# A change to a kernel

A Trainium2 kernel in Tile. Each change is traced through the code before it is run; then its result is given, and at the end why.

## The kernel

This version passes the check below. Parts that the changes do not touch are left out, as marked.

~~~python
import concourse.bass as bass
import concourse.tile as tile
from concourse import mybir
from concourse.masks import make_identity
F32 = mybir.dt.float32
I32 = mybir.dt.int32
AF = mybir.ActivationFunctionType
ALU = mybir.AluOpType
AX = mybir.AxisListType
PSUM = bass.MemoryType.PSUM
DRAM = bass.MemoryType.DRAM
C = 128
RW = C + 2
HW = 56
L = HW * HW
TT = 112
TPI = L // TT
E = 8
FF = 512
KF = FF // 128
GT = 4
DI = 256
DS = 16
DR = 8
DC = 4
XR = DR + 2 * DS
SB = 2
NQ1 = 7
ROWS1 = HW // NQ1
CH1 = L // NQ1
TPC1 = CH1 // TT
POOL_C = (0, 4, 6, 7, 12, 15)
HD = 64
NB0 = 4
TS = 62
TR = 10
def tile_kernel(tc: tile.TileContext, a: dict, out: bass.AP):
    nc = tc.nc
    N = a["x"].shape[0]
    T = N * L
    CAP = int(1.25 * T / E)
    ZR = E * CAP
    COLS = N * TPI
    QB = COLS // 128
    assert CAP % TT == 0
    x_d = a["x"].rearrange("n c h w -> n c (h w)")
    out_d = out.rearrange("n c h w -> n c (h w)")
    with (
        tc.tile_pool(name="dram", bufs=1, space=DRAM) as dram,
        tc.tile_pool(name="dram2", bufs=3, space=DRAM) as dram2,
        tc.tile_pool(name="const", bufs=1) as const,
    ):
        buf_d = dram.tile([E * CAP, RW], F32, name="buf_d")
        res_d = dram.tile([T, C], F32, name="res_d")
        zero = const.tile([TT, 1, RW], F32, name="zero")
        nc.gpsimd.memset(zero, 0.0)
        nc.gpsimd.memset(zero[:, :, C + 1].bitcast(I32), T)
        ident = const.tile([128, 128], F32, name="ident")
        make_identity(nc, ident)
        mean_w = const.tile([128, 128], F32, name="mean_w")
        nc.vector.memset(mean_w, 1.0 / C)
        perm = const.tile([TT, TT], F32, name="perm")
        nc.vector.memset(perm, 0.0)
        for k in (HW - 1, 3 * HW - 1):
            nc.gpsimd.affine_select(
                out=perm, in_=perm, compare_op=ALU.not_equal, fill=1.0, base=-k, pattern=[[1, TT]],
                channel_multiplier=1,
            )
        eps5 = const.tile([128, 1], F32, name="eps5")
        nc.vector.memset(eps5, 1e-5)
        eps6 = const.tile([128, 1], F32, name="eps6")
        nc.vector.memset(eps6, 1e-6)
        def column(v, name):
            t = const.tile([v.shape[0], 1], F32, name=name)
            nc.sync.dma_start(out=t, in_=v.unsqueeze(1))
            return t
        routed = tc.tile_pool(name="route", bufs=1)
        route = routed.__enter__()
        picks = [route.tile([TT, COLS], F32, name=f"pick{k}") for k in range(2)]
        less = route.tile([TT, COLS], F32, name="less")
        first = route.tile([TT, E], F32, name="first")
        for e in range(E):
            nc.vector.memset(first[:, e : e + 1], float(E - e))
        NP = HW // 2
        with (
            tc.tile_pool(name="w1", bufs=1) as wp,
            tc.tile_pool(name="c1", bufs=2) as cp,
            tc.tile_pool(name="pc1", bufs=3, space=PSUM) as pconv,
            tc.tile_pool(name="pi1", bufs=2, space=PSUM) as pin,
            tc.tile_pool(name="po1", bufs=2, space=PSUM) as pot,
            tc.tile_pool(name="pl1", bufs=1, space=PSUM) as plg,
        ):
            wg = wp.tile([C, E], F32, name="wg")
            nc.sync.dma_start(out=wg, in_=a["L0_conv_Wg"])
            def rows(v, n, name):
                t = wp.tile([TT, n], F32, name=name)
                nc.sync.dma_start(out=t, in_=v.partition_broadcast(TT))
                return t
            bg = rows(a["L0_conv_bg"], E, "bg")
            dwb = rows(a["L0_conv_dw_bias"], C, "dwb")
            lng = rows(a["L0_conv_ln_gamma"], C, "lng0")
            lnb = rows(a["L0_conv_ln_beta"], C, "lnb0")
            taps_d = dram.tile([C, TR * TS], F32, name="taps_d")
            toep_d = dram.tile([TT, C, 8, HW], F32, name="toep_d")
            slots2 = [wp.tile([TT, C, NB0 * (NP + 1)], F32, name=f"xc{i}") for i in range(2)]
            xt = wp.tile([C, (HW + 2) * HW], F32, name="xt")
            nc.gpsimd.memset(xt, 0.0)
            taps = xt[:, : TR * TS].rearrange("c (y x) -> c y x", x=TS)
            dwk = a["L0_conv_dw_kernel"].rearrange("c o h w -> (c o) h w")
            for y in range(7):
                nc.sync.dma_start(out=taps[:, 7 - y, 52:59], in_=dwk[:, y, :])
            nc.sync.dma_start(out=taps_d, in_=xt[:, : TR * TS])
            nc.gpsimd.memset(xt[:, :HW], 0.0)
            def fill(b, i):
                n = b * NB0 + i
                nc.sync.dma_start(out=xt[:, HW : HW + L], in_=x_d[n])
                for j0 in range(0, NP + 1, 4):
                    w = min(4, NP + 1 - j0)
                    p = pin.tile([TT, 4, C], F32, name="p_in")
                    for j in range(w):
                        nc.tensor.transpose(p[:, j, :], xt[:, (j0 + j) * TT : (j0 + j + 1) * TT], ident)
                    o = i * (NP + 1) + j0
                    nc.scalar.copy(slots2[b % 2][:, :, o : o + w], p[:, :w, :].rearrange("p j c -> p c j"))
            def conv(b, c0):
                tp = []
                for c in range(c0, c0 + 4, 2):
                    t = cp.tile([TT, 2, 8, HW], F32, name="toep", bufs=5)
                    if b == 0:
                        raw = cp.tile([TT, 2, 8, TS], F32, name="raw", tag="xa", bufs=3)
                        for r in range(2):
                            nc.sync.dma_start(
                                out=raw[r * HW : (r + 1) * HW].rearrange("k c y x -> k c (y x)"),
                                in_=bass.AP(
                                    tensor=taps_d.tensor, offset=c * TR * TS + (1 - r) * TS,
                                    ap=[[1, HW], [TR * TS, 2], [1, 8 * TS]],
                                ),
                            )
                        nc.scalar.copy(t, raw[:, :, :, :HW])
                        nc.gpsimd.dma_start(out=toep_d[:, c : c + 2], in_=t)
                    else:
                        nc.sync.dma_start(out=t, in_=toep_d[:, c : c + 2])
                    tp.append(t)
                s4 = slots2[b % 2][:, c0 : c0 + 4, :].rearrange("p c (i j) -> p c i j", i=NB0)
                pc = pconv.tile([TT, 4, NB0, NP], F32, name="pc")
                for c in range(4):
                    for k, o in enumerate((1, 2, 0, 3)):
                        lo, hi = max(0, 1 - o), min(NP, NP + 2 - o)
                        nc.tensor.matmul(
                            pc[:, c, :, lo:hi], lhsT=tp[c // 2][:, c % 2, 6 - 2 * o : 8 - 2 * o, :],
                            rhs=s4[:, c, :, lo + o - 1 : hi + o - 1], start=k == 0, stop=k == 3,
                        )
                nc.vector.tensor_tensor(
                    s4[:, :, :, :NP].rearrange("p c i j -> p c i j"), pc,
                    dwb[:, c0 : c0 + 4].unsqueeze(2).unsqueeze(3).to_broadcast([TT, 4, NB0, NP]), ALU.add,
                )
            def norm(b, i, q):
# ... lines 157 to 159 left out
                st = cp.tile([TT, w, 6], F32, name="st")
                mv = cp.tile([TT, w, 2], F32, name="mv")
# ... lines 162 to 165 left out
                rs = cp.tile([TT, w], F32, name="rs")
                nc.scalar.activation(rs, mv[:, :, 1], AF.Sqrt, bias=eps6[:TT])
                nc.vector.reciprocal(rs, rs)
                nm = cp.tile([TT, w], F32, name="nm")
                nc.vector.scalar_tensor_tensor(nm, mv[:, :, 0], -1.0, rs, ALU.mult, ALU.mult)
                xa = cp.tile([TT, 2 * 8 * TS], F32, name="xa", bufs=3)[:, : w * C].rearrange("p (j c) -> p j c", c=C)
                for j in range(w):
                    nc.scalar.activation(
                        xa[:, j, :], xv[:, :, j], AF.Identity, bias=nm[:, j : j + 1], scale=rs[:, j : j + 1]
                    )
                nc.gpsimd.tensor_tensor(xa, xa, lng.unsqueeze(1).to_broadcast([TT, w, C]), ALU.mult)
                nc.gpsimd.tensor_tensor(xa, xa, lnb.unsqueeze(1).to_broadcast([TT, w, C]), ALU.add)
                col = (b * NB0 + i) * TPI + q * w
                nc.sync.dma_start(
                    out=res_d[col * TT : (col + w) * TT, :].rearrange("(k p) c -> p k c", p=TT), in_=xa
                )
                pl = plg.tile([TT, w, E], F32, name="p_lg")
                for j0 in range(0, w, 4):
                    g = min(4, w - j0)
                    p = pot.tile([C, 4, TT], F32, name="p_xa")
                    for j in range(g):
                        nc.tensor.transpose(p[:, j, :], xa[:, j0 + j, :], ident[:TT, :TT])
                    xc = cp.tile([C, 4, TT], F32, name="xc_lg")
                    nc.scalar.copy(xc[:, :g, :], p[:, :g, :])
                    for j in range(g):
                        nc.tensor.matmul(pl[:, j0 + j, :], lhsT=xc[:, j, :], rhs=wg, start=True, stop=True)
                if i == 0 and q == 0:
                    lgs[b] = cp.tile([TT, NB0 * TPI, E], F32, name="lg")
                o = i * TPI + q * w
                nc.vector.tensor_tensor(lgs[b][:, o : o + w, :], pl, bg.unsqueeze(1).to_broadcast([TT, w, E]), ALU.add)
            def top2(b):
                n = NB0 * TPI
                big = [TT, n, E]
                cols = slice(b * n, (b + 1) * n)
                lg = lgs.pop(b)
                oh = cp.tile(big, F32, name="oh", bufs=1)
                first_b = first.unsqueeze(1).to_broadcast(big)
                v = cp.tile([TT, 2, n], F32, name="v", bufs=1)
                for k in range(2):
                    nc.vector.tensor_reduce(v[:, k, :], lg, AX.X, ALU.max)
                    nc.vector.tensor_tensor(oh, lg, v[:, k, :].unsqueeze(2).to_broadcast(big), ALU.is_equal)
                    nc.vector.tensor_tensor(oh, oh, first_b, ALU.mult)
                    nc.vector.tensor_reduce(picks[k][:, cols], oh, AX.X, ALU.max)
                    if k == 0:
                        nc.vector.tensor_tensor(
                            oh, first_b, picks[k][:, cols].unsqueeze(2).to_broadcast(big), ALU.is_equal
                        )
                        nc.vector.scalar_tensor_tensor(lg, oh, -3.0e38, lg, ALU.mult, ALU.add)
                nc.vector.tensor_tensor(less[:, cols], v[:, 1, :], v[:, 0, :], ALU.subtract)
            NB = N // NB0
            lgs = {}
            for i in range(NB0):
                fill(0, i)
            for b in range(NB + 1):
                work = []
                for i in range(NB0):
                    if b > 0:
                        work += [(norm, b - 1, i, q) for q in range(4)]
                    if b + 1 < NB:
                        work.append((fill, b + 1, i))
                if b > 0:
                    work.append((top2, b - 1))
                for k in range(C // 4):
                    if b < NB:
                        conv(b, 4 * k)
                    for w in work[k * len(work) // 32 : (k + 1) * len(work) // 32]:
                        w[0](*w[1:])
        buf_t = buf_d.rearrange("(k p) c -> p k c", p=TT)
        for k in range(0, E * CAP // TT, 80):
            nc.sync.dma_start(out=buf_t[:, k : k + 80, :], in_=zero.to_broadcast([TT, 80, RW]))
        with (
            tc.tile_pool(name="rt", bufs=1) as rt,
            tc.tile_pool(name="rs", bufs=2) as rs,
            tc.tile_pool(name="rp", bufs=2, space=PSUM) as rp,
        ):
            ones_tt = rt.tile([TT, TT], F32, name="ones_tt")
            nc.vector.memset(ones_tt, 1.0)
            before = rt.tile([TT, TT], F32, name="before")
            nc.gpsimd.affine_select(
                out=before, in_=ones_tt, compare_op=ALU.is_gt, fill=0.0, base=0,
                pattern=[[1, TT]], channel_multiplier=-1,
            )
            pb = rp.tile([TT, TT], F32, name="p_before", tag="tot")
            nc.tensor.matmul(pb, lhsT=before, rhs=perm, start=True, stop=True)
            half = rt.tile([TT, TT], F32, name="half")
            nc.vector.tensor_copy(half, pb)
            pb = rp.tile([TT, TT], F32, name="p_before", tag="tot")
            nc.tensor.matmul(pb, lhsT=half, rhs=perm, start=True, stop=True)
            nc.vector.tensor_copy(before, pb)
            ones_row = rt.tile([TT, COLS], F32, name="ones_row")
            nc.vector.memset(ones_row, 1.0)
            slots = [route.tile([128, QB, TT], I32, name=f"slot{k}") for k in range(2)]
            gates = [route.tile([128, QB, TT], F32, name=f"gate{k}") for k in range(2)]
            key = rt.tile([TT, E, COLS], F32, name="key")
            m = rt.tile([TT, COLS], F32, name="m")
            w0 = rt.tile([TT, COLS], F32, name="w0")
            w1 = rt.tile([TT, COLS], F32, name="w1")
            nc.scalar.activation(w1, less, AF.Exp)
            nc.vector.tensor_scalar_add(w0, w1, 1.0)
            nc.vector.reciprocal(w0, w0)
            nc.vector.tensor_tensor(w1, w1, w0, ALU.mult)
            nc.vector.tensor_scalar_max(m, w0, 0.5)
            for e in range(E):
                second = rs.tile([TT, COLS], F32, name="second")
                for k, t in enumerate((key[:, e, :], second)):
                    nc.vector.scalar_tensor_tensor(t, picks[k], float(E - e), m, ALU.is_equal, ALU.mult)
                nc.vector.scalar_tensor_tensor(key[:, e, :], key[:, e, :], -0.5, second, ALU.add, ALU.add)
            cnt = rt.tile([TT, E], F32, name="cnt")
            def totals():
                p = rp.tile([TT, E], F32, name="p_tot", tag="tot")
                nc.tensor.matmul(p, lhsT=ones_tt, rhs=cnt, start=True, stop=True)
                return p
            EV = E // 2
            thr = rt.tile([TT, E], F32, name="thr")
            cand = rt.tile([TT, E], F32, name="cand")
            odd = rt.tile([TT, E], F32, name="odd")
            step = rt.tile([TT, E], F32, name="step")
            need = rt.tile([TT, E], F32, name="need")
            nc.vector.memset(need[:, :EV], float(CAP))
            nc.vector.memset(need[:, EV:], float(2 * CAP - T))
            nc.vector.memset(thr, 0.0)
            def count(lim, op, shift):
                nc.vector.tensor_scalar(odd[:, EV:], lim[:, EV:], -(2.0**25), shift, ALU.mult, ALU.add)
                for e in range(EV, E):
                    sign = rs.tile([TT, COLS], F32, name="sign")
                    nc.scalar.activation(
                        sign, key[:, e, :], AF.Sign, bias=odd[:, e : e + 1], scale=2.0**25,
                        accum_out=cnt[:, e : e + 1],
                    )
                for e in range(EV):
                    junk = rs.tile([TT, COLS], F32, name="junk")
                    nc.vector.tensor_scalar(
                        junk, key[:, e, :], lim[:, e : e + 1], None, op, ALU.add, accum_out=cnt[:, e : e + 1]
                    )
            for b in range(1, 25):
                nc.vector.tensor_scalar_add(cand, thr, 2.0**-b)
                count(cand, ALU.is_ge, 1.0)
                nc.vector.tensor_tensor(step, totals(), need, ALU.is_ge)
                nc.vector.scalar_tensor_tensor(thr, step, 2.0**-b, thr, ALU.mult, ALU.add)
            count(thr, ALU.is_gt, -1.0)
            room = rt.tile([TT, E], F32, name="room")
            p = totals()
            nc.vector.tensor_scalar(room[:, :EV], p[:, :EV], -1.0, float(CAP), ALU.mult, ALU.add)
            nc.vector.tensor_scalar(room[:, EV:], p[:, EV:], -0.5, float(CAP - T // 2), ALU.mult, ALU.add)
            PB = min(448, COLS)
            NB = COLS // PB
            assert NB * PB == COLS and NB <= 2
            tots = [[rt.tile([TT, 1 + COLS], F32, name=f"tot{k}_{i}") for i in range(2)] for k in range(2)]
            for k in range(2):
                for i in range(2):
                    nc.vector.memset(tots[k][i][:, 0:1], 0.0)
            masks = [dict() for e in range(E)]
            def mask(e):
                for k, op in enumerate((ALU.is_gt, ALU.is_equal)):
                    t = masks[e][k] = rs.tile([TT, COLS], F32, name=f"mask{k}")
                    nc.vector.tensor_scalar(t, key[:, e, :], thr[:, e : e + 1], None, op)
                    pin = masks[e]["in", k] = rp.tile([TT, NB, 512], F32, name=f"p_in{k}", bufs=1)
                    pall = rp.tile([TT, NB, 512], F32, name="p_all", bufs=1)
                    for j in range(NB):
                        mj = t[:, j * PB : (j + 1) * PB]
                        nc.tensor.matmul(pall[:, j, :PB], lhsT=ones_tt, rhs=mj, start=True, stop=True)
                        nc.tensor.matmul(pin[:, j, :PB], lhsT=before, rhs=mj, start=True, stop=True)
                    nc.scalar.copy(
                        tots[k][e % 2][:, 1:].rearrange("p (j t) -> p j t", j=NB), pall[:, :, :PB]
                    )
            sl = [rt.tile([TT, COLS], F32, name=f"sl{k}") for k in range(2)]
            for k in range(2):
                nc.vector.memset(sl[k], 0.0)
            mask(0)
            for e in range(E):
                if e + 1 < E:
                    mask(e + 1)
                gt, eq = masks[e][0], masks[e][1]
                rk = []
                for k in range(2):
                    r = rs.tile([TT, COLS], F32, name=f"rk{k}")
                    nc.vector.tensor_tensor_scan(r, ones_row, tots[k][e % 2][:, :COLS], 0.0, ALU.mult, ALU.add)
                    rv = r.rearrange("p (j t) -> p j t", j=NB)
                    nc.vector.tensor_tensor(rv, masks[e]["in", k][:, :, :PB], rv, ALU.add)
                    rk.append(r)
                lim = room[:, e : e + 1]
                nc.vector.scalar_tensor_tensor(eq, rk[1], lim, eq, ALU.is_lt, ALU.mult)
                nc.vector.tensor_tensor(gt, gt, eq, ALU.add)
                nc.vector.scalar_tensor_tensor(rk[0], rk[1], lim, rk[0], ALU.min, ALU.add)
                nc.vector.scalar_tensor_tensor(rk[0], rk[0], float(e * CAP - ZR), gt, ALU.add, ALU.mult)
                nc.vector.scalar_tensor_tensor(eq, picks[0], float(E - e), rk[0], ALU.is_equal, ALU.mult)
                nc.vector.tensor_tensor(sl[0], sl[0], eq, ALU.add)
                nc.vector.tensor_tensor(sl[1], sl[1], rk[0], ALU.add)
            nc.vector.tensor_tensor(sl[1], sl[1], sl[0], ALU.subtract)
            for k in range(2):
                nc.vector.tensor_scalar_add(sl[k], sl[k], float(ZR))
            for k, w in enumerate((w0, w1)):
                nc.vector.scalar_tensor_tensor(w, sl[k], float(ZR), w, ALU.is_lt, ALU.mult)
            for q in range(QB):
                for k, w in enumerate((w0, w1)):
                    p = rp.tile([128, 2, TT], F32, name="p_turn", tag="tot")
                    for i, v in enumerate((sl[k], w)):
                        nc.tensor.transpose(p[:, i, :], v[:, q * 128 : (q + 1) * 128], ident[:TT, :TT])
                    nc.vector.tensor_copy(slots[k][:, q, :], p[:, 0, :])
                    nc.scalar.copy(gates[k][:, q, :], p[:, 1, :])
        def apart(i, group):
            inst = i.ins
            tc.declare_no_dep(inst, group=group, reason="the rows differ")
            tc.add_to_no_dep_group(group, inst)
        with tc.tile_pool(name="dispc", bufs=1) as dc, tc.tile_pool(name="disp", bufs=3) as dp:
            backs = []
            for k in range(2):
                bi = dc.tile([128, QB, TT], I32, name=f"bi{k}")
                nc.gpsimd.iota(bi, pattern=[[128 * TT, QB], [1, TT]], base=0, channel_multiplier=TT)
                backs.append(bi)
            last = nc.gpsimd.to_reg(ZR - 1)
            XT = 28
            res_b = res_d[:T, :].rearrange("(q j p) c -> q j p c", j=128, p=TT)
            for q in range(QB):
                for p0 in range(0, TT, XT):
                    for k in range(2):
                        ps = slice(p0, p0 + XT)
                        xg = dp.tile([128, XT, RW], F32, name=f"xg{k}")
                        nc.sync.dma_start(out=xg[:, :, :C], in_=res_b[q, :, ps, :])
                        nc.vector.tensor_copy(xg[:, :, C], gates[k][:, q, ps])
                        nc.vector.tensor_copy(xg[:, :, C + 1].bitcast(I32), backs[k][:, q, ps])
                        for j in range(XT):
                            apart(nc.gpsimd.indirect_dma_start(
                                out=buf_d[:, :],
                                out_offset=bass.IndirectOffsetOnAxis(ap=slots[k][:, q, p0 + j : p0 + j + 1], axis=0),
                                in_=xg[:, j, :], in_offset=None, bounds_check=last, oob_is_err=False,
                            ), "scatter")
        routed.__exit__(None, None, None)
        with (
            tc.tile_pool(name="ew", bufs=2) as ew,
            tc.tile_pool(name="eb", bufs=3) as eb,
            tc.tile_pool(name="ept", bufs=2, space=PSUM) as ept,
            tc.tile_pool(name="eph", bufs=3, space=PSUM) as eph,
            tc.tile_pool(name="epy", bufs=2, space=PSUM) as epy,
        ):
            lsr = ew.tile([128, C], F32, name="lsr", bufs=1)
            nc.sync.dma_start(
                out=lsr, in_=a["L0_conv_layer_scale"].rearrange("c a b -> (c a b)").partition_broadcast(128)
            )
            todo = []
            def products(e, tiles, xb, xc, w1t, w2t, b1t, b2t):
                rows = sum(tiles)
                hh = eb.tile([128, KF, GT * 128], F32, name="hh")
                for k in range(KF):
                    ph = eph.tile([128, GT * 128], F32, name="ph")
                    nc.tensor.matmul(
                        ph[:, :rows], lhsT=w1t[:, k * 128 : (k + 1) * 128], rhs=xc[:, :rows], start=True, stop=True
                    )
                    nc.scalar.activation(hh[:, k, :rows], ph[:, :rows], AF.Gelu, bias=b1t[:, k : k + 1])
                py = epy.tile([128, GT, C], F32, name="py")
                for j, n in enumerate(tiles):
                    for k in range(KF):
                        nc.tensor.matmul(
                            py[:n, j, :], lhsT=hh[:, k, j * 128 : j * 128 + n], rhs=w2t[:, k, :],
                            start=k == 0, stop=k == KF - 1,
                        )
                ys = eb.tile([128, GT, C], F32, name="ys", bufs=6)
                for j, m, n in wholes(tiles):
                    nc.vector.tensor_tensor(
                        ys[:n, j:m, :], py[:n, j:m, :], b2t[:n].unsqueeze(1).to_broadcast([n, m - j, C]), ALU.add
                    )
                    nc.vector.tensor_tensor(
                        ys[:n, j:m, :], ys[:n, j:m, :], xb[:n, j:m, C : C + 1].to_broadcast([n, m - j, C]), ALU.mult
                    )
                for j, n in enumerate(tiles):
                    apart(nc.gpsimd.indirect_dma_start(
                        out=res_d[:, :],
                        out_offset=bass.IndirectOffsetOnAxis(ap=xb[:n, j, C + 1 : C + 2].bitcast(I32), axis=0),
                        in_=ys[:n, j, :], in_offset=None, bounds_check=last, oob_is_err=False, compute_op=ALU.add,
                    ), f"back{e}")
            def wholes(tiles):
                runs = []
                for j, n in enumerate(tiles):
                    if runs and runs[-1][2] == n:
                        runs[-1][1] = j + 1
                    else:
                        runs.append([j, j + 1, n])
                return runs
            last = nc.gpsimd.to_reg(T - 1)
            for e in range(E):
                w1t = ew.tile([C, FF], F32, name="w1t")
                nc.sync.dma_start(out=w1t, in_=a["L0_conv_W1"][e])
                w2t = ew.tile([128, KF, C], F32, name="w2t")
                nc.sync.dma_start(out=w2t, in_=a["L0_conv_W2"][e].rearrange("(k p) d -> p k d", p=128))
                b1t = ew.tile([128, KF], F32, name="b1t")
                nc.sync.dma_start(out=b1t, in_=a["L0_conv_b1"][e].rearrange("(k p) -> p k", p=128))
                nc.vector.tensor_tensor(w2t, w2t, lsr.unsqueeze(1).to_broadcast([128, KF, C]), ALU.mult)
                b2t = ew.tile([128, C], F32, name="b2t")
                nc.sync.dma_start(out=b2t, in_=a["L0_conv_b2"][e].partition_broadcast(128))
                nc.vector.tensor_tensor(b2t, b2t, lsr, ALU.mult)
                for i0 in range(0, CAP, GT * 128):
                    rows = min(GT * 128, CAP - i0)
                    tiles = [min(128, rows - j) for j in range(0, rows, 128)]
                    xb = eb.tile([128, GT, RW], F32, name="xb", bufs=10)
                    for j, m, n in wholes(tiles):
                        r0 = e * CAP + i0 + j * 128
                        nc.sync.dma_start(
                            out=xb[:n, j:m, :],
                            in_=buf_d[r0 : r0 + (m - j) * n, :].rearrange("(k p) c -> p k c", p=n),
                        )
                    pt = ept.tile([C, GT * 128], F32, name="ept")
                    for j, n in enumerate(tiles):
                        nc.tensor.transpose(pt[:, j * 128 : j * 128 + n], xb[:n, j, :C], ident[:n, :n])
                    xc = eb.tile([C, GT * 128], F32, name="xc")
                    nc.scalar.copy(xc[:, :rows], pt[:, :rows])
                    if todo:
                        products(*todo.pop())
                    todo.append((e, tiles, xb, xc, w1t, w2t, b1t, b2t))
            products(*todo.pop())
        with (
            tc.tile_pool(name="w3", bufs=1) as wp,
            tc.tile_pool(name="p3", bufs=2, space=PSUM) as pmm,
        ):
            def mm_tile(name):
                return pmm.tile([128, 512], F32, name=name, tag="mm")
            def load(v, shape, name, pool=wp):
                t = pool.tile(shape, F32, name=name)
                nc.sync.dma_start(out=t, in_=v)
                return t
            def halves(v, name, pool=wp):
                return load(v.rearrange("(h p) -> p h", p=128), [128, 2], name, pool)
            cv1t = load(a["cv1_wT"], [C, C], "cv1t")
            cv1b = column(a["L1_conv_cv1_b"], "cv1b")
            def turned(v, t):
                for h in range(2):
                    nc.sync.dma_start(
                        out=t[h * HD : (h + 1) * HD],
                        in_=v[h * 128 : (h + 1) * 128].rearrange("(r d) k -> d r k", r=2),
                    )
            xpt = wp.tile([128, 2, XR], F32, name="xpt")
# ... lines 496 to 499 left out
            c1b3 = wp.tile([128, 2, 1], F32, name="c1b")
# ... lines 501 to 503 left out
            aneg = wp.tile([128, 2, DS], F32, name="aneg")
# ... lines 505 to 516 left out
            bnt = wp.tile([128, 2, 2], F32, name="bnt")
            for k in range(2):
                for r in range(2):
                    for j, v in enumerate((bbi, bsc)):
                        nc.scalar.copy(bnt[k * HD : (k + 1) * HD, r, j : j + 1], v[r * HD : (r + 1) * HD, :])
            wk = wp.tile([C, DC, DI], F32, name="wk")
            wz = wp.tile([C, DI], F32, name="wz")
            wo = wp.tile([128, 2, C], F32, name="wo")
            dd = wp.tile([128, 2, 128], F32, name="dd")
            dwd = wp.tile([C, 9, C], F32, name="dwd1")
            cv1c = wp.tile([C, C], F32, name="cv1c")
            cv1cb = wp.tile([C, 1], F32, name="cv1cb")
            zb = wp.tile([128, 2], F32, name="zb")
            early = wp.tile([DC - 1, DI], F32, name="early")
            with tc.tile_pool(name="w3t", bufs=1) as wt:
# ... lines 532 to 534 left out
                dcol = wt.tile([128, 2, 1], F32, name="dcol")
# ... lines 536 to 538 left out
                row = wt.tile([C, 1], F32, name="row")
                nc.vector.tensor_reduce(row, cv1t, AX.X, ALU.add)
                nc.vector.tensor_scalar_mul(row, row, -1.0 / C)
                nc.vector.tensor_scalar(cv1c, cv1t, row, None, ALU.add)
                p = mm_tile("p_mb")
                nc.tensor.matmul(p[:, 0:1], lhsT=mean_w, rhs=cv1b, start=True, stop=True)
                nc.vector.tensor_tensor(cv1cb, cv1b, p[:, 0:1], ALU.subtract)
                gb = wt.tile([128, 2, C], F32, name="gb")
                nc.sync.dma_start(out=gb[:, 0, :], in_=a["L1_conv_ln_g"].partition_broadcast(128))
                nc.sync.dma_start(out=gb[:, 1, :], in_=a["L1_conv_ln_b"].partition_broadcast(128))
                inp = wt.tile([128, 4, C], F32, name="inp")
# ... lines 550 to 553 left out
                junk = wt.tile([128, 4, C], F32, name="junk")
                wb = wt.tile([128, 4], F32, name="wb")
                nc.vector.tensor_tensor(junk, inp, gb[:, 1:2, :].to_broadcast([128, 4, C]), ALU.mult)
                nc.vector.tensor_reduce(wb, junk, AX.X, ALU.add)
                nc.vector.tensor_tensor(inp, inp, gb[:, 0:1, :].to_broadcast([128, 4, C]), ALU.mult)
                wm = wt.tile([128, 4], F32, name="wm")
                nc.vector.tensor_reduce(wm, inp, AX.X, ALU.add)
                nc.vector.tensor_scalar_mul(wm, wm, 1.0 / C)
                nc.vector.tensor_tensor(inp, inp, wm.unsqueeze(2).to_broadcast([128, 4, C]), ALU.subtract)
                nc.vector.tensor_copy(zb, wb[:, 2:4])
                c1w = wt.tile([128, 2, DC], F32, name="c1w")
                turned(a["L1_conv_conv1d_w"].rearrange("i o k -> i (o k)"), c1w)
                miss = wt.tile([128, 2, DC], F32, name="miss")
                nc.vector.tensor_tensor(miss, c1w, wb[:, 0:2].unsqueeze(2).to_broadcast([128, 2, DC]), ALU.mult)
                for k in range(1, DC):
                    nc.vector.tensor_tensor(miss[:, :, k], miss[:, :, k], miss[:, :, k - 1], ALU.add)
                nc.vector.tensor_tensor(c1b, c1b, miss[:, :, DC - 1], ALU.add)
                p = mm_tile("p_ms")
                for h in range(2):
# ... lines 573 to 576 left out
                    nc.tensor.transpose(p[: DC - 1, h * 128 : (h + 1) * 128], junk[:, h, : DC - 1], ident)
                nc.scalar.copy(early, p[: DC - 1, :DI])
                for k in range(DC + 1):
                    p = mm_tile("p_wk")
                    for h in range(2):
                        if k < DC:
                            s = wt.tile([128, C], F32, name="inx_s", bufs=2)
# ... lines 584 to 586 left out
                        nc.tensor.transpose(p[:, h * 128 : (h + 1) * 128], s, ident)
                    nc.scalar.copy(wk[:, k, :] if k < DC else wz, p[:, :DI])
                cvgt = load(a["cv2_wT"][C:, :], [C, C], "cvgt", wt)
                wop = load(a["L1_conv_out_proj_w"], [C, DI], "wop", wt)
                p = mm_tile("p_wo")
                for h in range(2):
# ... lines 593 to 595 left out
                    )
                nc.scalar.copy(wo.rearrange("p h c -> p (h c)"), p[:, :DI])
            layer1(locals())
def layer1(s):
# ... lines 600 to 603 left out
    G = N * NQ1
# ... lines 605 to 607 left out
    with (
        tc.tile_pool(name="l1", bufs=1) as one,
        tc.tile_pool(name="l2", bufs=2) as two,
        tc.tile_pool(name="l3", bufs=3) as three,
        tc.tile_pool(name="pda", bufs=1, space=PSUM) as pda,
        tc.tile_pool(name="py3", bufs=1, space=PSUM) as pyp,
    ):
        dts = [one.tile([128, 2, W1], F32, name=f"dt{i}") for i in range(2)]
        for t in dts:
            nc.vector.memset(t[:, :, 0:1], 1e30)
        das = [pda.tile([128, 1024], F32, name=f"da{i}")[:, 512 - W1 : 512 + W1] for i in range(2)]
        dbs = [one.tile([128, 2 * W1], F32, name=f"db{i}") for i in range(DS)]
        dbv = [t.rearrange("p (h t) -> p h t", h=2) for t in dbs]
        for t in dbv:
            nc.gpsimd.memset(t[:, :, 0:1], 0.0)
        zeros3 = one.tile([128, DC - 1], F32, name="zeros")
        nc.vector.memset(zeros3, 0.0)
        zeros = zeros3[:, :2]
        half3 = one.tile([TT, TPC1], F32, name="half3")
        nc.vector.memset(half3, 1.5)
        xhs = [one.tile([C, ROWS1 + 2, HW + 2], F32, name=f"xh{i}") for i in range(3)]
        for t in xhs:
            nc.vector.memset(t, 0.0)
        def fetch(g):
            n, q = divmod(g, NQ1)
            d = st[g]
            t0 = n * L + q * CH1
            d["x1"] = three.tile([C, CH1], F32, name="x1", bufs=5)
            nc.sync.dma_start(out=d["x1"], in_=x_d[n, :, q * CH1 : (q + 1) * CH1])
            d["yg"] = two.tile([TT, TPC1, C], F32, name="yg")
            nc.sync.dma_start(
                out=d["yg"], in_=res_d[t0 : t0 + CH1, :].rearrange("(j p) c -> p j c", p=TT)
            )
        def moe_pe(g):
            d = st[g]
            yg = d.pop("yg")
            d["p_moe"] = p = mm_tile("p_moe")
            nc.tensor.matmul(p[:, :CH1], lhsT=ident, rhs=d["x1"], start=True, stop=False)
            for j in range(TPC1):
                nc.tensor.matmul(
                    p[:, j * TT : (j + 1) * TT], lhsT=yg[:, j, :], rhs=perm, start=False, stop=j == TPC1 - 1
                )
        def moe_act(g):
            d = st[g]
            nc.scalar.copy(d["x1"], d.pop("p_moe")[:, :CH1])
        def cv1_pe(g, name, w):
            d = st[g]
            d[name] = p = mm_tile(name)
            nc.tensor.matmul(p[:, :CH1], lhsT=s[w], rhs=d["x1"], start=True, stop=True)
        def cv1_act(g):
            n, q = divmod(g, NQ1)
            d = st[g]
            xh = d["xh"] = xhs[g % 3]
            nc.scalar.activation(
                xh[:, 1 : ROWS1 + 1, 1 : HW + 1], d.pop("p_cv1")[:, :CH1].rearrange("p (r w) -> p r w", w=HW),
                AF.Identity, bias=s["cv1b"],
            )
        def edges_act(g):
            n, q = divmod(g, NQ1)
            xh = st[g]["xh"]
            if q > 0:
                last = st[g - 1]["xh"]
                nc.scalar.copy(last[:, ROWS1 + 1, 1 : HW + 1], xh[:, 1, 1 : HW + 1])
                nc.scalar.copy(xh[:, 0, 1 : HW + 1], last[:, ROWS1, 1 : HW + 1])
            else:
                nc.gpsimd.memset(xh[:, 0, 1 : HW + 1], 0.0)
            if q == NQ1 - 1:
                nc.gpsimd.memset(xh[:, ROWS1 + 1, 1 : HW + 1], 0.0)
        def sq_act(g):
            d = st[g]
            sq = d["sq"] = one.tile([C, CH1], F32, name="sq")
            nc.scalar.activation(sq, d.pop("p_cvc")[:, :CH1], AF.Square, bias=s["cv1cb"])
        def var_pe(g):
            d = st[g]
            sq = d.pop("sq")
            d["p_var"] = p = mm_tile("p_var")
            for j in range(TPC1):
                nc.tensor.matmul(
                    p[:TT, j : j + 1], lhsT=sq[:, j * TT : (j + 1) * TT], rhs=mean_w[:, 0:1], start=True, stop=True
                )
        def rstd_act(g):
            d = st[g]
            d["v"] = two.tile([TT, TPC1], F32, name="v")
            nc.scalar.activation(d["v"], d.pop("p_var")[:TT, :TPC1], AF.Identity, bias=eps5[:TT])
            d["r"] = two.tile([TT, TPC1], F32, name="r")
            nc.scalar.activation(d["r"], d["v"], AF.Ln)
            nc.scalar.activation(d["r"], d["r"], AF.Exp, scale=-0.5)
        def rstd_pool(g):
            d = st[g]
            v, r = d.pop("v"), d["r"]
            w = two.tile([TT, TPC1], F32, name="rw")
            nc.gpsimd.tensor_tensor(w, r, r, ALU.mult)
            nc.gpsimd.tensor_tensor(w, w, v, ALU.mult)
            nc.gpsimd.tensor_scalar(w, w, -0.5, 1.5, ALU.mult, ALU.add)
            nc.gpsimd.tensor_tensor(r, r, w, ALU.mult)
        def bc_pe(g):
            d = st[g]
            r = d.pop("r")
            d["p_bc"] = p = mm_tile("p_bc")
            for j in range(TPC1):
                nc.tensor.matmul(
                    p[:, j * TT : (j + 1) * TT], lhsT=r[:, j : j + 1].to_broadcast([TT, 128]),
                    rhs=ident[:TT, :TT], start=True, stop=True,
                )
        def te_dve(g):
            d = st[g]
            te = d["te"] = two.tile([C, DC - 1 + CH1], F32, name="te")
            nc.vector.tensor_tensor(
                te[:, DC - 1 :].rearrange("p (r w) -> p r w", w=HW), d["xh"][:, 1 : ROWS1 + 1, 1 : HW + 1],
                d.pop("p_bc")[:, :CH1].rearrange("p (r w) -> p r w", w=HW), ALU.mult,
            )
        def te_act(g):
            last = zeros3 if g % NQ1 == 0 else st[g - 1]["te"][:, CH1:]
            nc.scalar.copy(st[g]["te"][:, : DC - 1], last)
        def xm_pe(g, h):
            d = st[g]
# ... lines 724 to 731 left out
            if first:
                nc.tensor.matmul(
                    p[:, : DC - 1], lhsT=s["early"][:, hs], rhs=ident[: DC - 1, : DC - 1], start=False, stop=True
                )
        def silus(g):
            if g < G:
                d = st[g]
                xm = d["xm"] = two.tile([128, 2, CH1], F32, name="xm")
                zs = d["zs"] = three.tile([128, 2, CH1], F32, name="zs")
# ... lines 741 to 759 left out
        def px_pe(g):
            d = st[g]
            d["p_x"] = p = mm_tile("p_x")
            for h in range(2):
                nc.tensor.matmul(
                    p[:XR, :CH1], lhsT=s["xpt"][:, h, :], rhs=d["xm"][:, h, :], start=h == 0, stop=h == 1
                )
        def px_act(g):
            d = st[g]
            xd = d["xd"] = two.tile([XR, CH1], F32, name="xd")
            nc.scalar.copy(xd, d.pop("p_x")[:XR, :CH1])
            bc_d = d["bc_d"] = s["dram2"].tile([XR, CH1], F32, name="bc_d")
            nc.sync.dma_start(out=bc_d[DR:, :], in_=xd[DR:, :])
        def dt_pe(g, h):
            d = st[g]
            d[f"p_dt{h}"] = p = mm_tile("p_dt")
            nc.tensor.matmul(
                p[:, :CH1], lhsT=s["dtt"][:, h * 128 : (h + 1) * 128], rhs=d["xd"][:DR, :], start=True, stop=True
            )
        def sp_abs(g, h):
            d = st[g]
            if h == 0:
                for name in ("e", "m"):
                    d[name] = one.tile([128, 2, CH1], F32, name=f"sp_{name}")
            p = d.pop(f"p_dt{h}")[:, :CH1]
            b = s["dtb"][:, h : h + 1]
            nc.scalar.activation(d["e"][:, h, :], p, AF.Abs, bias=b)
            nc.scalar.activation(d["m"][:, h, :], p, AF.Relu, bias=b)
        def sp_exp(g):
            d = st[g]
            nc.scalar.activation(d["e"], d["e"], AF.Exp, scale=-1.0)
        def sp_one(g):
            d = st[g]
            d["u"] = one.tile([128, 2, CH1], F32, name="sp_u")
            nc.scalar.add(d["u"], d["e"], 1.0)
        def sp_w(g):
            d = st[g]
            d["w"] = one.tile([128, 2, CH1], F32, name="sp_w")
            nc.scalar.activation(d["w"], d["u"], AF.Identity, bias=1.0, scale=-1.0)
        def sp_ln(g):
            d = st[g]
            nc.scalar.activation(d["u"], d["u"], AF.Ln)
        def sp_pe(g, names):
            d = st[g]
            for name in names:
                if name == "w":
                    d["p_sp"] = [mm_tile("p_sp") for r in range(2)]
                tiles(d["p_sp"], lambda rs, h: ident[rs, rs], d.pop(name), name == "w", name == "u")
        def sp_act(g, r):
            d = st[g]
            if r == 0:
                d["dt"] = dts[g % 2]
            nc.scalar.copy(d["dt"][:, r, 1:], d["p_sp"][r][:, :CH1])
        def du_pool(g):
            d = st[g]
            d["du"] = two.tile([128, 2, W1], F32, name="du")[:, :, 1:]
            nc.gpsimd.tensor_tensor(d["du"], d["dt"][:, :, 1:], d["xm"], ALU.mult)
        def lt_pe(g, ts):
            d = st[g]
            if ts[0] == 0:
                d["p_l"] = [mm_tile("p_l") for r in range(2)]
            R = ROWS1 // 2
            for t in ts:
                dy, dx = divmod(t, 3)
                for r in range(2):
                    rs = slice(r * HD, (r + 1) * HD)
                    for k in range(2):
                        nc.tensor.matmul(
                            d["p_l"][r][k * HD : (k + 1) * HD, : CH1 // 2], lhsT=s["dwd"][rs, t, rs],
                            rhs=d["xh"][rs, dy + k * R : dy + (k + 1) * R, dx : dx + HW], start=t == 0, stop=t == 8,
                        )
        def lt_act(g, r):
            d = st[g]
            if r == 0:
                d["lt"] = two.tile([C, CH1], F32, name="lt")
            lt, p = d["lt"], d["p_l"][r]
            rs = slice(r * HD, (r + 1) * HD)
            for k in range(2):
                ks = slice(k * HD, (k + 1) * HD)
                nc.scalar.activation(
                    lt[rs, k * CH1 // 2 : (k + 1) * CH1 // 2], p[ks, : CH1 // 2], AF.Identity,
                    bias=s["bnt"][ks, r, 0:1], scale=s["bnt"][ks, r, 1:2],
                )
        def yz_dve(g):
            d = st[g]
            d["yz"] = one.tile([128, 2, CH1], F32, name="yz")
            nc.vector.tensor_tensor(d["yz"], d.pop("py")[:, :, :CH1], d.pop("zs"), ALU.mult)
        def tiles(ps, lhsT, rhs, start, stop):
            for r in range(2):
                rs = slice(r * HD, (r + 1) * HD)
                for h in range(2):
                    nc.tensor.matmul(
                        ps[r][h * HD : (h + 1) * HD, :CH1], lhsT=lhsT(rs, h), rhs=rhs[rs, h, :],
                        start=start, stop=stop,
                    )
        def py(g):
            return [st[g]["py"][:, r, :] for r in range(2)]
        def dd_pe(g):
            d = st[g]
            d["py"] = pyp.tile([128, 2, 512], F32, name="py3")
            tiles(py(g), lambda rs, h: s["dd"][rs, h, rs], d["xm"], True, False)
        def out_pe(g):
            d = st[g]
            d["p_out"] = p = mm_tile("p_out")
            nc.tensor.matmul(p[:, :CH1], lhsT=ident, rhs=d.pop("x1"), start=True, stop=False)
            nc.tensor.matmul(p[:, :CH1], lhsT=s["cvlt"], rhs=d.pop("lt"), start=False, stop=False)
            yz = d.pop("yz")
            for r in range(2):
                nc.tensor.matmul(p[:, :CH1], lhsT=s["wo"][:, r, :], rhs=yz[:, r, :], start=False, stop=r == 1)
        def out_act(g):
            n, q = divmod(g, NQ1)
            ot = two.tile([C, CH1], F32, name="ot")
            nc.scalar.activation(ot, st[g].pop("p_out")[:, :CH1], AF.Identity, bias=s["cv2b"])
            nc.sync.dma_start(out=out_d[n, :, q * CH1 : (q + 1) * CH1], in_=ot)
        def bc_load(u, which):
            g, i = divmod(u, DS)
            if i % SB == 0:
                t = three.tile([128, SB, CH1], F32, name=which)
                r = DR + i + (DS if which == "cb" else 0)
                nc.sync.dma_start(out=t, in_=st[g]["bc_d"][r : r + SB, :].partition_broadcast(128))
                for k in range(SB):
                    units[u + k][which] = t[:, k, :].unsqueeze(1).to_broadcast([128, 2, CH1])
        def db_pool(u):
            g, i = divmod(u, DS)
            nc.gpsimd.tensor_tensor(dbv[i][:, :, 1:], st[g]["du"], units[u].pop("bb"), ALU.mult)
        def exp_act(u):
            g, i = divmod(u, DS)
            da = das[u % 2]
            for h in range(2):
                nc.scalar.activation(
                    da[:, h * W1 : (h + 1) * W1], st[g]["dt"][:, h, :], AF.Exp, scale=s["aneg"][:, h, i : i + 1]
                )
        def scan_dve(u):
            i = u % DS
            w = units[u]
            da = das[u % 2]
            hs = three.tile([128, 2 * W1], F32, name="hs", bufs=2) if i in POOL_C else da
            nc.vector.tensor_tensor_scan(hs, da, dbs[i], 0.0, ALU.mult, ALU.add)
            w["hs"] = hs.rearrange("p (h t) -> p h t", h=2)
        def cmul(u, eng):
            w = units[u]
            w["prod"] = three.tile([128, 2, CH1], F32, name="prod", bufs=5)
            eng.tensor_tensor(w["prod"], w["hs"][:, :, 1:], w.pop("cb"), ALU.mult)
        def carry_act(u):
            g, i = divmod(u, DS)
            hs = units[u].pop("hs")
            last = zeros if g % NQ1 == NQ1 - 1 else hs[:, :, CH1]
            nc.scalar.copy(dbv[i][:, :, 0], last)
        def sum_pe(u):
            g, i = divmod(u, DS)
            tiles(py(g), lambda rs, h: ident[rs, rs], units[u].pop("prod"), False, i == DS - 1)
        U = DS * G
        work = {}
        def at(off, fn, *args):
            for g in range(G):
                work.setdefault(DS * g + off, []).append((fn, g) + args)
# ... lines 916 to 954 left out
        def valid(u):
            return 0 <= u < U
        with tc.manual_schedule():
            for t in range(-40, U + 24):
# ... lines 959 to 967 left out
                if valid(t - 1) and (t - 1) % DS in POOL_C:
                    cmul(t - 1, nc.gpsimd)
                if valid(t - 1):
                    carry_act(t - 1)
# ... lines 972 to 988 left out
_TRANSPOSED = {
# ... lines 990 to 995 left out
_REPLACED = ("L1_conv_cv1_w", "L1_conv_x_proj_w", "L1_conv_dt_proj_w", "L1_conv_cv2_w")
def kernel(**inputs):
# ... lines 998 to 1002 left out
    for k in _REPLACED:
        del host[k]
    nc = bacc.Bacc("TRN2", target_bir_lowering=False, num_devices=1)
    arrays, args = {}, {}
    for name, v in host.items():
        v = np.ascontiguousarray(v)
        arrays[f"in_{name}"] = v
        args[name] = nc.dram_tensor(f"in_{name}", v.shape, mybir.dt.from_np(v.dtype), kind="ExternalInput").ap()
    shape = host["x"].shape
    out = nc.dram_tensor("out_0", shape, F32, kind="ExternalOutput").ap()
# ... lines 1013 to 1017 left out
~~~

## The check

Each version is built for the chip and then run in the instruction-level simulator with its race detector on. The run must end, and the outputs must be finite and agree with the reference within bounds. A version can fail by a data race, a semaphore race, a deadlock, NaN or inf, wrong values, a read of memory that it has not written, or a refusal by the build. The simulator fills memory that was never written with NaN and refuses most reads of bytes that still belong to an earlier tile. Tile gives a tile its slot at its first write; tiles of one tag take their slots in the order in which the code first writes them, while other ready work may be reordered; a deadlock over slots is found when the kernel is built. The race detector takes semaphore waits and drains, with what follows from them, as order. Queue order serves between TensorE's matmuls and transposes, except in the row-tile case below; on another engine it does not order a compute instruction's write after an earlier compute instruction's read, whatever the distance. It also counts as data races, when nothing orders them, two engines on one PSUM bank and 32-partition quadrant, reads included; two matmuls from different row tiles of one tiling mode into one bank and quadrant; and two Pool instructions in which different Q7 cores both read or both write the same 16 partitions, the cores being counted from each operand's start partition. A wait on an engine's compute instruction covers its earlier compute instructions. Most reads of SBUF or PSUM bytes last written under another tensor's name are refused, padding included.

## Change 1, to the kernel above

~~~diff
--- before.py
+++ after.py
@@ -50,7 +50,7 @@
         tc.tile_pool(name="dram2", bufs=3, space=DRAM) as dram2,
         tc.tile_pool(name="const", bufs=1) as const,
     ):
-        buf_d = dram.tile([E * CAP, RW], F32, name="buf_d")
+        buf_d = dram.tile([E * CAP + 2 * T, RW], F32, name="buf_d")
         res_d = dram.tile([T, C], F32, name="res_d")
         zero = const.tile([TT, 1, RW], F32, name="zero")
         nc.gpsimd.memset(zero, 0.0)
@@ -230,7 +230,7 @@
                         conv(b, 4 * k)
                     for w in work[k * len(work) // 32 : (k + 1) * len(work) // 32]:
                         w[0](*w[1:])
-        buf_t = buf_d.rearrange("(k p) c -> p k c", p=TT)
+        buf_t = buf_d[: E * CAP].rearrange("(k p) c -> p k c", p=TT)
         for k in range(0, E * CAP // TT, 80):
             nc.sync.dma_start(out=buf_t[:, k : k + 80, :], in_=zero.to_broadcast([TT, 80, RW]))
         with (
@@ -356,12 +356,23 @@
                 nc.vector.tensor_scalar_add(sl[k], sl[k], float(ZR))
             for k, w in enumerate((w0, w1)):
                 nc.vector.scalar_tensor_tensor(w, sl[k], float(ZR), w, ALU.is_lt, ALU.mult)
+            own_i = rt.tile([128, 2, QB, TT], I32, name="own_i")
+            for k in range(2):
+                nc.gpsimd.iota(
+                    own_i[:, k], pattern=[[128 * TT, QB], [1, TT]], base=k * T, channel_multiplier=TT
+                )
+            own = rt.tile([128, 2, QB, TT], F32, name="own")
+            nc.scalar.copy(own, own_i)
             for q in range(QB):
                 for k, w in enumerate((w0, w1)):
                     p = rp.tile([128, 2, TT], F32, name="p_turn", tag="tot")
                     for i, v in enumerate((sl[k], w)):
                         nc.tensor.transpose(p[:, i, :], v[:, q * 128 : (q + 1) * 128], ident[:TT, :TT])
-                    nc.vector.tensor_copy(slots[k][:, q, :], p[:, 0, :])
+                    spare = rs.tile([128, TT], F32, name="spare")
+                    nc.vector.scalar_tensor_tensor(
+                        spare, p[:, 0, :], float(ZR), own[:, k, q, :], ALU.is_equal, ALU.mult
+                    )
+                    nc.vector.tensor_tensor(slots[k][:, q, :], p[:, 0, :], spare, ALU.add)
                     nc.scalar.copy(gates[k][:, q, :], p[:, 1, :])
         def apart(i, group):
             inst = i.ins
@@ -373,7 +384,6 @@
                 bi = dc.tile([128, QB, TT], I32, name=f"bi{k}")
                 nc.gpsimd.iota(bi, pattern=[[128 * TT, QB], [1, TT]], base=0, channel_multiplier=TT)
                 backs.append(bi)
-            last = nc.gpsimd.to_reg(ZR - 1)
             XT = 28
             res_b = res_d[:T, :].rearrange("(q j p) c -> q j p c", j=128, p=TT)
             for q in range(QB):
@@ -388,7 +398,7 @@
                             apart(nc.gpsimd.indirect_dma_start(
                                 out=buf_d[:, :],
                                 out_offset=bass.IndirectOffsetOnAxis(ap=slots[k][:, q, p0 + j : p0 + j + 1], axis=0),
-                                in_=xg[:, j, :], in_offset=None, bounds_check=last, oob_is_err=False,
+                                in_=xg[:, j, :], in_offset=None,
                             ), "scatter")
         routed.__exit__(None, None, None)
         with (
~~~

### Trace

1. The diff, in order.
 - Hunk 1: `buf_d` grows from `[E * CAP, RW]` to `[E * CAP + 2 * T, RW]` in the `dram` pool.
 - Hunk 2: `buf_t`, the view for the zero fill, is taken from `buf_d[: E * CAP]`.
 - Hunk 3: in pool `rt`, `own_i` (I32) and `own` (F32), both `[128, 2, QB, TT]`, written by two Pool iotas and one ScalarE copy. In pool `rs` (bufs=2), `spare` `[128, TT]`. The copy from PSUM tag "tot" into `slots` becomes a `scalar_tensor_tensor` and a `tensor_tensor`.
 - Hunk 4: the register `last = nc.gpsimd.to_reg(ZR - 1)` goes.
 - Hunk 5: the scatter loses `bounds_check=last, oob_is_err=False`.

2. Sizes. N is not printed. `COLS = N * TPI` with TPI=28, `QB = COLS // 128` must cover all columns, and `NB <= 2` with `PB = min(448, COLS)` bounds COLS at 896. The rearrange of `res_d` with j=128 also needs COLS to be a multiple of 128. So N=32, COLS=896, QB=7, T=100352, CAP=15680, ZR=E*CAP=125440. The new `buf_d` has 125440+200704=326144 rows of 520 bytes, about 170 MB in HBM, against 24 GiB for a core pair.

3. Zero fill. Does the view still cover what the experts read? `buf_d[: E * CAP]` has 125440 rows, so k runs over 1120, in 14 steps of 80. The last step is 1040:1120. Without the slice the view would be longer than the loop, but the fill would be the same. The experts read `r0 = e * CAP + i0 + j * 128`, at most up to row 125440. Rows from ZR on are never read anywhere, so leaving them unfilled exposes no NaN.

4. What `sl` holds for a dropped choice. Both start at 0. Each expert adds `eq` or `rk[0]`, which are products with the mask `gt`. A dropped token has `gt`=0, hence a product of zero. Taken tokens get rank + e*CAP - ZR, between -125440 and -1. `sl[1] - sl[0]` subtracts the same integer, so it is exactly 0 for a dropped second choice. Could an expert that was not picked take a token? Its key is -0.5 while `thr` starts at 0 and only grows, so `is_gt` and `is_equal` are both false. After `tensor_scalar_add(sl[k], sl[k], float(ZR))` a dropped choice is exactly 125440.0, and a taken one is below that.

5. The equality after the transpose. Does `p[:, 0, :]` equal ZR bit for bit? The transpose has fp32 input, fp32 identity and fp32 PSUM output. The PSUM page of the Trainium skill says that a transpose writes the input dtype uncast. 125440 is an integer below 2^24, so it is exact as data and as the fp32 immediate `float(ZR)`. The test holds for dropped choices alone.

6. The numbers in `own`. The iota gives 14336*q + t + 112*partition + k*T. For k=0, q=0, partition 0, t=0 it is 0. For k=0, q=3, partition 64, t=5 it is 43008+7168+5=50181. The last, k=1, q=6, partition 127, t=111, is 100352+86016+14224+111=200703. The map is one to one over 0..2T-1. Its layout matches `p`: `v[:, q * 128 : (q + 1) * 128]` is [112, 128], turned into [128, 112], so partition is column in block and free index is t. `own[:, k, q, :]` has shape [128, 112], as do `spare` and `slots[k][:, q, :]`.
 The base of 100352 exceeds 16 bits; the Trainium skill does not say how wide the field is. Nothing printed shows it refused.

7. Conversion. ScalarE computes in fp32; 200703 is below 2^24, so `nc.scalar.copy(own, own_i)` is exact. The sum, at most 125440+200703=326143, is also exact, and the VectorE output casts it to I32 in SBUF. Adding `spare`=0 keeps a taken slot. A dropped choice with own=0 gets row 125440, which exists.

8. Operand rules. The `scalar_tensor_tensor` reads one tensor from PSUM (`p`) and one from SBUF (`own`); the `tensor_tensor` reads `p` and `spare`. The skill's PSUM page allows a VectorE instruction one PSUM tensor input, and each has exactly one. Neither writes PSUM. GpSimd touches only `own_i` in SBUF. All operands start at partition 0.

9. Ordering. The two iotas write disjoint halves of `own_i` with the same start partition, so each Q7 core keeps its own 16 partitions. The ScalarE copy reads both halves and Tile gives it waits on Pool. VectorE's first read of `own` waits on ScalarE. `spare` is written and read on VectorE, a tracked dependency; its third allocation reuses the first slot, whose reader precedes it in the program, and its release is tracked too. The ScalarE read of `p[:, 1, :]` shares a bank with the VectorE reads; Tile serialises same-bank pairs within a tensor. The reuse of a "tot" slot by the next transposes waits for all three readers. No cycle appears: none of those readers needs a later "tot" tile.

10. Space. Added per partition: 6272+6272+2*448=13440 bytes. Resident: `route` about 23.3 KB, `rt` about 66.2 KB, `rs` seven names at 7168 bytes, about 50.2 KB, `const` about 2.3 KB. With the addition this is about 155 KB, far below 208 KiB. PSUM is unchanged: "tot" 2 banks, `p_in0`, `p_in1` and `p_all` 2 each, 8 in all.

11. Scatter without bounds. Is every index in range? Taken: 0..125439. Dropped: 125440..326143, the last row of `buf_d`. So no access leaves the tensor. Is any row repeated? The group "scatter" drops the dependencies between these DMAs, and the DMA page of the skill warns that a repeated destination index keeps one writer's data. Taken slots were already distinct, spare rows are distinct by step 6, and k=0 and k=1 are T apart. A clamp or shared dump row would have collided here; this one does not.

12. Order against others. `out=buf_d[:, :]` still covers the fill's rows, so the scatters follow the zero fill, and the expert loads of `buf_d` follow the scatters. `apart` removes edges only inside the group.

13. The removed register. Its only user was this scatter. `products` uses `last`, assigned later by `last = nc.gpsimd.to_reg(T - 1)` before the first call. Unfilled expert rows still carry index T and are skipped there. Dropped choices land in rows that no expert loads, so they contribute nothing, as before.

14. The omitted parts of `norm`, `silus`, `xm_pe` and `kernel` do not bear on this.

15. Weighing. No fault was found. The riskiest new access is the unbounded scatter of dropped rows under removed dependencies. It is closed by `base=k * T` with `pattern=[[128 * TT, QB], [1, TT]]`, `channel_multiplier=TT`, which makes each row unique, and by the `2 * T` extra rows. The residue is builder behaviour for the large base or an indirect DMA without a bound. The forecast is a pass.

Verdict before the run: it passes the check (chance of passing: 90 in 100).

### Result

The version passed the check. It also gave the right result on a Trainium2 chip.

## Why change 1 passed

A near version failed with a data race:

~~~text
RaceCondition: Single-core race (core 0)
WRITE(buf_d_62) without proper synchronization with prior op WRITE(buf_d_62) that updates DMASW0_49 to 144, but this WRITE only waited on DMASW0_49 >= 128. Both are SDMA packets (numbered per (queue, engine) ring, over the whole run, in the order their producers registered them): prior is packet #64 on SWDGE queue 0 (qPoolDynamic) engine 0; current is packet #65 on SWDGE queue 0 (qPoolDynamic) engine 0: same ring (engine 0), but no packet from #64 up to (not including) #65 carries DMB or WB, and a bit on the later packet itself orders nothing before it. Remedy: DMB or WB on the earlier packet  [cut]
[cut]
~~~

From that version to this one:

~~~diff
--- before.py
+++ after.py
@@ -51,5 +51,5 @@
         tc.tile_pool(name="const", bufs=1) as const,
     ):
-        buf_d = dram.tile([E * CAP + 128, RW], F32, name="buf_d")
+        buf_d = dram.tile([E * CAP + 2 * T, RW], F32, name="buf_d")
         res_d = dram.tile([T, C], F32, name="res_d")
         zero = const.tile([TT, 1, RW], F32, name="zero")
@@ -357,8 +357,11 @@
             for k, w in enumerate((w0, w1)):
                 nc.vector.scalar_tensor_tensor(w, sl[k], float(ZR), w, ALU.is_lt, ALU.mult)
-            lane_i = rt.tile([128, 1], I32, name="lane_i")
-            nc.gpsimd.iota(lane_i, pattern=[[0, 1]], base=0, channel_multiplier=1)
-            lane = rt.tile([128, 1], F32, name="lane")
-            nc.vector.tensor_copy(lane, lane_i)
+            own_i = rt.tile([128, 2, QB, TT], I32, name="own_i")
+            for k in range(2):
+                nc.gpsimd.iota(
+                    own_i[:, k], pattern=[[128 * TT, QB], [1, TT]], base=k * T, channel_multiplier=TT
+                )
+            own = rt.tile([128, 2, QB, TT], F32, name="own")
+            nc.scalar.copy(own, own_i)
             for q in range(QB):
                 for k, w in enumerate((w0, w1)):
@@ -367,5 +370,7 @@
                         nc.tensor.transpose(p[:, i, :], v[:, q * 128 : (q + 1) * 128], ident[:TT, :TT])
                     spare = rs.tile([128, TT], F32, name="spare")
-                    nc.vector.tensor_scalar(spare, p[:, 0, :], float(ZR), lane, ALU.is_equal, ALU.mult)
+                    nc.vector.scalar_tensor_tensor(
+                        spare, p[:, 0, :], float(ZR), own[:, k, q, :], ALU.is_equal, ALU.mult
+                    )
                     nc.vector.tensor_tensor(slots[k][:, q, :], p[:, 0, :], spare, ALU.add)
                     nc.scalar.copy(gates[k][:, q, :], p[:, 1, :])
~~~

The riskiest place is the scatter of dropped choices. `declare_no_dep` in `apart` removes the dependencies between all the scatter DMAs, so their rows must not repeat, within one DMA or across DMAs that no remaining wait orders. Taken slots are distinct by rank. Dropped choices all hold `float(ZR)` = 125440, and the scatter no longer has a bound to discard them.

What keeps them apart is `own_i`: `base=k * T` with `pattern=[[128 * TT, QB], [1, TT]]` and `channel_multiplier=TT` gives every choice its own number from 0 to 200703. `buf_d` has `2 * T` extra rows to hold them, the last being 326143.

The near version added only `lane`, the partition number, and 128 rows. Within one DMA the 128 rows were distinct, but two DMAs whose dropped choices sat in the same partition wrote the same row. The message reports two WRITEs to `buf_d` with nothing ordering packets #64 and #65, on the same ring. It does not name the rows; two dropped choices of one partition is the likely pair.

The rule comes from the message and from the DMA page of the Trainium skill: one engine or queue does not order two DMAs' writes. In the near version no expert loads the rows from 125440 on, so harm to its output on a chip is unlikely; not run.

The trace in hindsight. Step 11 decided it, resting on step 6: spare rows are distinct across all the DMAs, and `k=0` and `k=1` lie T apart. Its remark that a "shared dump row would have collided here" is what the near version's run shows.

The recount agrees: COLS 896, T 100352, ZR 125440, 50181 for the middle trip, 200703 and 326143 at the end, 13440 added bytes, 8 PSUM banks. 

The result settles the doubts left in steps 6 and 15: the builder takes a base of 100352 and an indirect DMA without a bound. The omitted lines named in step 14 carried no weight.

To carry over. When a bounds-checked discard in scatters declared independent is replaced by spare rows, check that each spare row is unique across all the DMAs of the group, not only within one, and that the buffer holds the largest index.
